# A change to a kernel

A Trainium2 kernel in raw Bass. Each change is traced through the code before it is run; then its result is given, and at the end why.

## The inputs

From the reference program:

~~~python
kernel_name = 'mk_seq_postln_d1_jaxref_r4_c0add1'
_drawn_inputs = setup_inputs
def setup_inputs(seed: int=0):
    np.random.seed(seed)
    _w = jnp.asarray
    def _L0_attn_setup():
        import jax, jax.numpy as jnp
        import numpy as np
        HIDDEN = 256
        STATE = 16
        BATCH = 4
        SEQ = 1024
        LN_EPS = 1e-05
        key = jax.random.key(seed)
        k_x, k_a, k_b, k_c, k_d = jax.random.split(key, 5)
        x = jax.random.normal(k_x, (BATCH, SEQ, HIDDEN), dtype=jnp.float32)
        A = jax.random.normal(k_a, (STATE, STATE), dtype=jnp.float32) * 0.1
        B = jax.random.normal(k_b, (STATE, HIDDEN), dtype=jnp.float32) * 0.1
        C = jax.random.normal(k_c, (HIDDEN, STATE), dtype=jnp.float32) * 0.1
        D = jax.random.normal(k_d, (HIDDEN, HIDDEN), dtype=jnp.float32) * 0.1
        gamma = jnp.ones((HIDDEN,), dtype=jnp.float32)
        beta = jnp.zeros((HIDDEN,), dtype=jnp.float32)
        return {'x': x, 'A': A, 'B': B, 'C': C, 'D': D, 'gamma': gamma, 'beta': beta}
    _L0_attn_in = _L0_attn_setup()
    def _L0_ffn_setup():
        import jax, jax.numpy as jnp
        import numpy as np
        BLOCK = 16
        _GRID = jnp.array([0.0, 0.5, 1.0, 1.5, 2.0, 3.0, 4.0, 6.0], dtype=jnp.float32)
        _MID = jnp.array([0.25, 0.75, 1.25, 1.75, 2.5, 3.5, 5.0], dtype=jnp.float32)
        def fp4_quant_dequant(x):
            shape = x.shape
            xb = x.reshape(shape[:-1] + (shape[-1] // BLOCK, BLOCK))
            scale = jnp.max(jnp.abs(xb), axis=-1, keepdims=True) / 6.0
            scale = jnp.maximum(scale, jnp.float32(1e-12))
            xn = xb / scale
            idx = jnp.searchsorted(_MID, jnp.abs(xn))
            q = _GRID[idx] * jnp.sign(xn) * scale
            return q.reshape(shape)
        def fp4_linear(x, w):
            xq = fp4_quant_dequant(x)
            wq = fp4_quant_dequant(w)
            return jnp.einsum('bsk,nk->bsn', xq, wq)
        key = jax.random.key(seed)
        k1, k2, k3, k4 = jax.random.split(key, 4)
        H, I = (256, 704)
        x = jax.random.normal(k1, (4, 1024, H), dtype=jnp.float32)
        w_gate = jax.random.normal(k2, (I, H), dtype=jnp.float32) * 0.02
        w_up = jax.random.normal(k3, (I, H), dtype=jnp.float32) * 0.02
        w_down = jax.random.normal(k4, (H, I), dtype=jnp.float32) * 0.02
        return {'x': x, 'w_gate': w_gate, 'w_up': w_up, 'w_down': w_down}
    _L0_ffn_in = _L0_ffn_setup()
    _d = {'L0_attn_x': _L0_attn_in['x'], 'L0_attn_A': _L0_attn_in['A'], 'L0_attn_B': _L0_attn_in['B'], 'L0_attn_C': _L0_attn_in['C'], 'L0_attn_D': _L0_attn_in['D'], 'L0_attn_gamma': _L0_attn_in['gamma'], 'L0_attn_beta': _L0_attn_in['beta'], 'L0_ffn_w_gate': _L0_ffn_in['w_gate'], 'L0_ffn_w_up': _L0_ffn_in['w_up'], 'L0_ffn_w_down': _L0_ffn_in['w_down']}
    _x0 = _d['L0_attn_x']
    _d['L0_attn_x'] = jax.random.normal(jax.random.fold_in(jax.random.key(seed), 1), (4, 2048, 256), dtype=_x0.dtype)
    del _x0
    return _d
def setup_inputs(seed=0):
    import zlib
    import numpy as np
    out = dict(_drawn_inputs(seed))
    spreads = {'L0_attn_gamma': (1.0, 0.2), 'L0_attn_beta': (0.0, 0.1)}
    factors = {}
    for name, (base, spread) in spreads.items():
        noise = np.random.default_rng([zlib.crc32(name.encode()), seed]).standard_normal(out[name].shape)
        drawn = base * np.exp(spread * noise) if base else spread * noise
        out[name] = jnp.asarray(drawn.astype(out[name].dtype))
    for name, factor in factors.items():
        out[name] = (out[name] * factor).astype(out[name].dtype)
    return out
~~~

## The kernel

This version passes the check below. Parts that the changes do not touch are left out, as marked.

~~~python
from contextlib import ExitStack
import concourse.bass as bass
from concourse import mybir
F32 = mybir.dt.float32
F32R = mybir.dt.float32r
ALU = mybir.AluOpType
ACT = mybir.ActivationFunctionType
AX_X = mybir.AxisListType.X
P = 128
CHUNK = 8
SUPER = 8
BLOCK = 16
# ... lines 13 to 18 left out
def ssm_fp4_ffn(nc, x, A, B, C, D, gamma, beta, w_gate, w_up, w_down, out):
    BATCH, SEQ, H = x.shape
    N = A.shape[0]
    FF = w_gate.shape[0]
    KH = H // P
# ... lines 24 to 27 left out
    SPB = CPB // SUPER
# ... lines 29 to 35 left out
    FB = FF // BLOCK
    FH = FF // 2
    GU = 2 * FF
    KD = [0, 128, 256, 384, 512, 640]
    REST = FF - KD[-1]
    KDA = 3
    NKD = len(KD)
    assert CHUNK * N == P and SUPER == CHUNK and SUPERS == P and BATCH == 4 and CPB == 2 * P
    assert H == 2 * P and FF == 704 and 2 * GU // P == 22
    WG_ROWS = GU // P
    W_COLS = WG_ROWS * H + KH * FF
    W_PIECES = [(0, 3 * H), (3 * H, 3 * H), (6 * H, 3 * H), (9 * H, 2 * H),
                (WG_ROWS * H, FF), (WG_ROWS * H + FF, FF)]
    W_GROUPS = [(0, "gu", 0, 2), (1, "gu", 2, 2), (1, "gu", 4, 2), (2, "gu", 6, 2), (2, "gu", 8, 1),
# ... lines 50 to 61 stand in the diff
            return ctx.enter_context(nc.sbuf_tensor(name, shape, dt))
        def bank(name):
            return ctx.enter_context(nc.psum_tensor(name, [P, 512], F32))
        def sem(name):
            return ctx.enter_context(nc.semaphore(name))
        ident = sb("ident", [P, P])
        neg_half = sb("neg_half", [P, 1])
# ... lines 69 to 76 left out
        wdHi = sb("wdHi", [P, NKD, H], F32R)
        wdLo = sb("wdLo", [P, NKD, H], F32R)
# ... lines 79 to 83 left out
        dRaw = sb("dRaw", [P, KH, H])
        cRaw = sb("cRaw", [P, KH, N])
# ... lines 86 to 103 left out
        class Region:
            def __init__(self, at, end):
                self.at, self.end = at, end
            def view(self, width):
                at = self.at
                self.at += width
# ... lines 110 to 135 stand in the diff
        htLo = sb("htLo", [P, 2, NKD, P], F32R)
        stTile = sb("stTile", [P, RING, P], F32R)
# ... lines 138 to 146 left out
        gu = ctx.enter_context(nc.psum_tensor("gu", [P, 3 * 512], F32))
        yb = bank("yb")
# ... lines 149 to 151 left out
        amH = gu[:, GU:GU + FB]
        xt = turned[:, 0:H]
        ht = turned[:, H:H + NKD * P]
        db = turned[:, 512:512 + H]
# ... lines 156 to 162 stand in the diff
        fFirst = turned[:, 512:512 + CPB]
        fLater = grid[:, 1024 - CPB:1024]
# ... lines 165 to 171 stand in the diff
        s_glo = sem("s_glo"); s_dT = sem("s_dT"); s_dDone = sem("s_dDone")
        s_pw = sem("s_pw"); s_pwc = sem("s_pwc"); s_g = sem("s_g"); s_gc = sem("s_gc")
        s_xt = sem("s_xt"); s_xth = sem("s_xth"); s_xtl = sem("s_xtl")
        s_loc = sem("s_loc"); s_last = sem("s_last"); s_wzero = sem("s_wzero"); s_wtwice = sem("s_wtwice")
        s_link = [sem(f"s_link{b}") for b in range(BATCH)]; s_linkc = [sem(f"s_linkc{b}") for b in range(BATCH)]
        s_ldn = [sem(f"s_ldn{r}") for r in range(RING)]
        s_pt = sem("s_pt"); s_ph = sem("s_ph"); s_pl = sem("s_pl")
        s_st_ps = sem("s_st_ps"); s_sthi = sem("s_sthi"); s_states = sem("s_states")
        s_wam = sem("s_wam"); s_wxn = sem("s_wxn"); s_wm = sem("s_wm"); s_wg = sem("s_wg")
# ... lines 181 to 206 left out
        def run(eng, ops):
            for step in range(TILES + max(lag for _, lag in ops)):
                for op, lag in ops:
                    if 0 <= step - lag < TILES:
                        op((step - lag) // CHUNK, (step - lag) % CHUNK)
        def done(h, m):
# ... lines 213 to 221 stand in the diff
            first = 0 if what == "dA" else KDA
            return ((wdLo if low else wdHi)[:, first:first + KDA, k * P:(k + 1) * P],
                    src[:, 0:KDA * P].rearrange("p (c k) -> p c k", k=P))
        def as_f32(ap):
            return ap.bitcast(F32)
# ... lines 227 to 233 stand in the diff
            return enter[0:rows, b * SPB:(b + 1) * SPB]
        def f_bank(b):
            return fLater if b else fFirst
        def chain_bank(b):
            return chainLater if b else chainFirst
# ... lines 239 to 245 stand in the diff
        @block.sync
        def _(sp):
            def load_x(h):
                if h >= 2:
# ... lines 250 to 259 stand in the diff
            part = FF - full * P
            rows3 = W_PIECES[0][1] // H
            def gate_rows(a, b):
                return w_gate[a * P:b * P, :].rearrange("(r p) k -> p r k", p=P)
            sp.dma_start(wg[:, 0:rows3, :], gate_rows(0, rows3)).then_inc(s_wload[0], 16)
            load_x(1)
            sp.dma_start(wg[:, rows3:full, :], gate_rows(rows3, full)).then_inc(s_wload[1], 16)
            sp.dma_start(wg[0:part, full, :], w_gate[full * P:FF, :]).then_inc(s_wload[1], 16)
            sp.dma_start(wg[part:P, full, :], w_up[0:P - part, :]).then_inc(s_wload[1], 16)
            sp.dma_start(wg[:, full + 1:WG_ROWS, :],
                         w_up[P - part:FF, :].rearrange("(r p) k -> p r k", p=P)).then_inc(s_wload[2], 16)
            sp.dma_start(wX[:, WG_ROWS * H:].rearrange("p (r k) -> p r k", k=FF),
                         w_down.rearrange("(r p) k -> p r k", p=P)).then_inc(s_wload[3], 16)
            sp.dma_start(gamma_b[:, :], gamma.unsqueeze(0).to_broadcast([P, H])).then_inc(s_bcast, 16)
            sp.dma_start(beta_b[:, :], beta.unsqueeze(0).to_broadcast([P, H])).then_inc(s_bcast, 16)
            sp.wait_ge(s_dDone, 2)
# ... lines 276 to 289 stand in the diff
                if tile >= TILES:
                    return
                if k >= RING:
                    sp.wait_ge(s_pt, k - RING + 1)
                sp.dma_start(xNext[:, k % RING, :], x_v[tile // CHUNK, :, tile % CHUNK, :]).then_inc(s_ldn[k % RING], 16)
            def load_states(h, m):
                tile = h * CHUNK + m
                slot, j, col = place(tile)
                r = m % RING
                rows = slice(N * (CHUNK - 1 - j), N * (CHUNK - j))
                sp.wait_ge(s_states, tile // PER_BATCH + 1)
# ... lines 301 to 307 stand in the diff
                if tile >= RING:
                    sp.wait_ge(s_xb, done(h, m - RING))
                sp.dma_start(xTile[:, r, :], x_v[h, :, j, :]).then_inc(s_ldx[r], 16)
                if tile >= RING:
                    sp.wait_ge(s_y, done(h, m - RING))
                load_states(h, m)
            def store(h, m):
                j, r = m % CHUNK, m % RING
                sp.wait_ge(s_out, done(h, m))
# ... lines 317 to 321 left out
        def _(pool):
# ... lines 323 to 335 left out
            def w_norm(k):
                at, n = W_PIECES[k]
                b0, nb = at // BLOCK, n // BLOCK
                pool.wait_ge(s_wam, k + 1)
                nc.gpsimd.tensor_tensor(blocks(wX[:, at:at + n]), blocks(wX[:, at:at + n]),
                                        each_block(wAm[:, 0, b0:b0 + nb], nb), ALU.mult).then_inc(s_wxn, 1)
            def w_scale(k):
                at, n = W_PIECES[k]
                b0, nb = at // BLOCK, n // BLOCK
                pool.wait_ge(s_wg, k + 1)
                nc.gpsimd.tensor_tensor(blocks(wM[:, at:at + n]), blocks(wM[:, at:at + n]),
                                        each_block(wAm[:, 1, b0:b0 + nb], nb), ALU.mult).then_inc(s_wq, 1)
                if at >= WG_ROWS * H:
                    half = (at - WG_ROWS * H) // FF
                    pool.wait_ge(s_wq, k + 1)
# ... lines 351 to 368 stand in the diff
                nc.gpsimd.tensor_tensor(xb[:, r, :], xTile[:, r, :], beta_b[:, :], ALU.add).then_inc(s_xb, 1)
            def rstd(src, dst, ready, signal):
                def op(h, m):
                    j = m % CHUNK
                    pool.wait_ge(ready, done(h, m))
                    nc.gpsimd.tensor_tensor(dst[:, j:j + 1], src[:, j:j + 1], neg_half[:, :], ALU.pow).then_inc(signal, 1)
# ... lines 375 to 387 left out
            def h_scale(h, m):
# ... lines 389 to 392 left out
                nc.gpsimd.tensor_tensor(hTail[:, m % 2, :].rearrange("p (a b k) -> p a b k", a=2, k=BLOCK),
                                        blocks(hq[:, m % 2, KD[-1]:FF]).unsqueeze(1).to_broadcast([P, 2, nb, BLOCK]),
                                        each_block(hSc[:, m % 4, FB - nb:], nb).unsqueeze(1).to_broadcast([P, 2, nb, BLOCK]),
                                        ALU.mult).then_inc(s_qh, 1)
            pow1 = rstd(ve1t, rs1, s_ve1, s_pow1)
# ... lines 398 to 404 stand in the diff
                act.wait_ge(s_pw, k)
                nc.scalar.copy(dst, pwBank[0:N, cols[0]:cols[1]].rearrange("p (a n) -> p a n", n=N)).then_inc(s_pwc, 1)
            def powers(e):
                if e == 0:
                    power_copy(1, power[:, 1:2, :], (0, N))
                    power_copy(1, qRev[:, CHUNK - 1:CHUNK, :], (0, N))
                    return
                power_copy(e + 1, power[:, 2 * e:2 * e + 2, :], (0, 2 * N))
                if e == LOG_C:
                    power_copy(e + 1, sRev[:, SUPER - 1:SUPER, :], (N, 2 * N))
                if e <= LOG_C + LOG_S:
                    rev, e0 = (qRev, e) if e <= LOG_C else (sRev, e - LOG_C)
                    n_new = 2 ** (e0 - 1)
                    power_copy(e + 1, rev[:, CHUNK - 2 ** e0:CHUNK - n_new, :], (2 * N, (2 + n_new) * N))
            def g_hi():
# ... lines 420 to 431 stand in the diff
                at, n = W_PIECES[k]
                act.wait_ge(s_wxn, k + 1)
                nc.scalar.activation(wM[:, at:at + n], wX[:, at:at + n], ACT.Abs, scale=MAGIC).then_inc(s_wm, 1)
            def w_hi(g):
                act.wait_ge(s_wt, g + 1)
# ... lines 437 to 443 stand in the diff
                if b >= 2:
                    for r in range(RING):
                        act.wait_ge(s_ld[r], 3 * 16 * (b - 1) * PER_BATCH // RING)
# ... lines 447 to 497 stand in the diff
                nc.scalar.activation(junk, yb[:, 0:H], ACT.Square, scale=1.0 / 16.0,
                                     accum_out=ms1[:, j:j + 1]).then_inc(s_sq1, 1)
            def plus_eps(src, dst, scale, ready, signal):
# ... lines 501 to 530 left out
            def next_hi(h, m):
# ... lines 532 to 536 left out
                nc.scalar.copy(xHi[:, slot, t, :, col:col + P],
                               xp.rearrange("p (c k) -> p c k", c=KH)).then_inc(s_ph, 1)
            def x_hi(h, m):
                act.wait_ge(s_tx, done(h, m))
                nc.scalar.copy(xtHi[:, m % 2, :, :].rearrange("p c k -> p (c k)"), xt).then_inc(s_xhi, 1)
            def silu_gate(h, m):
                act.wait_ge(s_gate, done(h, m))
                nc.scalar.activation(silu[:, m % 2, :], gu[:, 0:FF], ACT.Silu).then_inc(s_silu, 1)
            def h_abs(h, m):
                tile = h * CHUNK + m
# ... lines 547 to 553 stand in the diff
                act.wait_ge(s_t, done(h, m))
                nc.scalar.copy(htHi[:, m % 2, :, :].rearrange("p c k -> p (c k)"), ht).then_inc(s_hi, 1)
            ve1 = plus_eps(ms1, ve1t, 1.0, s_sq1, s_ve1)
            ve2 = plus_eps(ss2, ve2t, 1.0 / H, s_sq2, s_ve2)
            ve3 = plus_eps(ss3, ve3t, 1.0 / H, s_sq3, s_ve3)
            nm2 = neg_mean(sum2, nm2t, s_x1p, s_nm2)
            nm3 = neg_mean(sum3, nm3t, s_r, s_nm3)
            sq2 = spread(x1p, RING, nm2t, ss2, s_nm2, s_sq2)
# ... lines 562 to 574 left out
            def norm3(h, m):
                j, r = m % CHUNK, m % RING
                tile = h * CHUNK + m
                if tile >= RING:
                    act.wait_ge(s_st[r], done_dma(h, m - RING))
                act.wait_ge(s_nr3, done(h, m))
                nc.scalar.activation(outTile[:, r, :], x1[:, j, :], ACT.Identity, bias=nr3t[:, j:j + 1],
                                     scale=rs3[:, j:j + 1]).then_inc(s_out, 1)
# ... lines 583 to 590 stand in the diff
                dve_own[0] += 1
                ins.then_inc(s_dve, 1)
# ... lines 593 to 609 left out
            def w_scales(k):
                at, n = W_PIECES[k]
                b0, nb = at // BLOCK, n // BLOCK
                am, sc, up_ = (wAm[:, q, b0:b0 + nb] for q in range(3))
                for q, (first, count) in enumerate(((0, 1), (1, 3), (2, 1), (4, 1))):
                    if k == first:
                        dve.wait_ge(s_wload[q], 16 * count)
                own(nc.vector.tensor_reduce(am, blocks(wX[:, at:at + n]), AX_X, ALU.max, apply_absolute_value=True))
                nc.vector.tensor_scalar(sc, am, SIXTH, MIN_SCALE, ALU.mult, ALU.max)
                own(nc.vector.tensor_scalar(up_, am, SIXTH_UP, MIN_SCALE, ALU.mult, ALU.max))
                nc.vector.reciprocal(am, up_).then_inc(s_wam, 1)
            def w_round(k):
                at, n = W_PIECES[k]
                wx, wm = wX[:, at:at + n], wM[:, at:at + n]
                dve.wait_ge(s_wm, k + 1)
                own(nc.vector.scalar_tensor_tensor(out=wx, in0=wm, scalar=LEAST, in1=wx, op0=ALU.max, op1=ALU.add))
                nc.vector.scalar_tensor_tensor(out=wm, in0=wm, scalar=LEAST, in1=wx, op0=ALU.max,
                                               op1=ALU.subtract, reverse1=True).then_inc(s_wg, 1)
            def w_lo(g):
                dve.wait_ge(s_whi, g + 1)
                hi, _ = w_target(g, 0)
                dst, src = w_target(g, 1)
                nc.vector.tensor_tensor(dst, src, as_f32(hi), ALU.subtract).then_inc(s_wlo, 1)
            def link(b, k):
                to = chain_bank(b)
                mine = carry[:, b, :]
                dve.wait_ge(s_link[b], k + 1)
                if k == 0:
                    ins = nc.vector.tensor_copy(entering(b), to)
                elif k == 1:
                    dve.wait_ge(s_last, b + 1)
                    ins = nc.vector.tensor_tensor(mine[:, 1:], to[0:N, :], last_chunks(SUPER - 1), ALU.add)
                elif k < ROUNDS + 2:
                    d = 2 ** (k - 2)
                    ins = nc.vector.tensor_tensor(mine[:, 1 + d:], mine[:, 1 + d:], to[0:N, 0:SPB - d], ALU.add)
                else:
                    ins = nc.vector.tensor_tensor(entering(b), entering(b), to, ALU.add)
                ins.then_inc(s_linkc[b], 1)
            def states_lo(b):
                dve.wait_ge(s_sthi, b + 1)
# ... lines 650 to 656 stand in the diff
            def g_lo():
                dve.wait_ge(s_gc, 1)
                nc.vector.tensor_tensor(gLo[:, :, 0:P], gBank.rearrange("p (c k) -> p c k", c=KH),
# ... lines 660 to 712 stand in the diff
                    link(b, k)
            def states_rest(h, m):
                b, k = LINK_AT.get(h * CHUNK + m, (0, 0))
# ... lines 716 to 792 left out
            def add_x1(h, m):
                j = m % CHUNK
                dve.wait_ge(s_dn, done(h, m))
                nc.vector.scalar_tensor_tensor(out=x1[:, j, :], in0=db, scalar=1.0, in1=x1[:, j, :],
                                               op0=ALU.mult, op1=ALU.add,
# ... lines 798 to 804 stand in the diff
            def d_and_c():
                for c in range(KH):
                    for k in range(KH):
                        ins = nc.tensor.transpose(dBank[:, c * H + k * P:c * H + (k + 1) * P],
                                                  dRaw[:, k, c * P:(c + 1) * P], ident[:, :])
                ins.then_inc(s_dT, 1)
                for k in range(KH):
                    ins = nc.tensor.transpose(cBank[0:N, k * P:(k + 1) * P], cRaw[:, k, :], ident[:, :])
                ins.then_inc(s_dT, 1)
# ... lines 814 to 818 left out
            def powers(e):
                pe.wait_ge(s_pwc, copies[0])
                if e == 0:
                    nc.tensor.transpose(pwBank[0:N, 0:N], aRaw[:, :], ident[0:N, 0:N]).then_inc(s_pw, 1)
                    copies[0] += 2
                    return
                nc.tensor.matmul(pwBank[0:N, 0:N], pwT(e - 1), pw(e - 1), start=True, stop=True)
                ins = nc.tensor.matmul(pwBank[0:N, N:2 * N], pw(e - 1), pwT(e - 1), start=True, stop=True)
                copies[0] += 1
                if e == LOG_C:
                    copies[0] += 1
                if e <= LOG_C + LOG_S:
                    rev, e0 = (qRev, e) if e <= LOG_C else (sRev, e - LOG_C)
                    n_new = 2 ** (e0 - 1)
                    ins = nc.tensor.matmul(pwBank[0:N, 2 * N:(2 + n_new) * N], pw(e - 1),
                                           rev[:, CHUNK - n_new:CHUNK, :].rearrange("p a n -> p (a n)"),
                                           start=True, stop=True)
                    copies[0] += 1
# ... lines 837 to 843 stand in the diff
                                           start=True, stop=True)
                ins.then_inc(s_g, 1)
            def x_transposes(u):
                h, t = u // 4, 2 * (u % 4)
# ... lines 848 to 855 stand in the diff
                ins.then_inc(s_xt, 1)
            def w_transposes(g):
# ... lines 858 to 865 stand in the diff
                        ins = nc.tensor.transpose(to[:, q * P:(q + 1) * P], wM[:, at:at + P], ident[:, :])
                else:
                    for q, row in enumerate(KD[:KDA] if what == "dA" else KD[KDA:]):
                        at = WG_ROWS * H + k * FF + row
                        if row + P <= FF:
                            ins = nc.tensor.transpose(to[:, q * P:(q + 1) * P], wM[:, at:at + P], ident[:, :])
                            continue
                        pe.wait_ge(s_wtwice, k + 1)
                        ins = nc.tensor.transpose(to[:, q * P:(q + 1) * P], wTwice[:, k, :], ident[:, :])
                ins.then_inc(s_wt, 1)
            def split_products(to, terms, first=True, last=True, skip=False):
                passes = [(l, r) for (lh, ll), (rh, rl) in terms for l, r in ((lh, rh), (lh, rl), (ll, rh))]
                for q, (l, r) in enumerate(passes):
                    ins = nc.tensor.matmul(to, l, r, start=(first and q == 0), stop=(last and q == len(passes) - 1),
                                           skip_group_check=skip)
                return ins
# ... lines 882 to 896 stand in the diff
                to = chain_bank(b)
                mine = carry[:, b, :]
                if k == 0:
                    pe.wait_ge(s_last, b + 1)
                    pe.wait_ge(s_pwc, copies[0])
                    for c in range(SUPER - 1):
                        ins = nc.tensor.matmul(to, flat(sRev[:, 2 + c:2 + c + SUPER, :]), last_chunks(c),
                                               start=(c == 0), stop=(c == SUPER - 2))
                    ins.then_inc(s_link[b], 1)
# ... lines 906 to 915 left out
                else:
                    pe.wait_ge(s_qpad, 16 * SUPER)
                    cols = f_bank(b).rearrange("p (s c) -> p s c", c=SUPER)
                    for c in range(SUPER):
# ... lines 920 to 978 stand in the diff
                slot, t, col = place(tile)
                pe.wait_ge(s_ld[r], 3 * done_dma(h, m))
                if tile >= 1:
# ... lines 982 to 988 stand in the diff
                                             (dHi[:, c, :], dLo[:, c, :])) for c in range(KH)],
                               first=False).then_inc(s_y, 1)
            def next_turn(h, m):
                step = h * CHUNK + m
# ... lines 993 to 995 left out
                pe.wait_ge(s_ldn[k % RING], 16 * (k // RING + 1))
                pe.wait_ge(s_x1p, step)
# ... lines 998 to 1016 left out
            def x_turn(h, m):
# ... lines 1018 to 1023 left out
                for c in range(KH):
                    ins = nc.tensor.transpose(xt[:, c * P:(c + 1) * P], xm[:, m % 2, c * P:(c + 1) * P], ident[:, :])
                ins.then_inc(s_tx, 1)
            def ffn_up(k):
                first, last = GU_CUTS[k]
                def op(h, m):
# ... lines 1030 to 1032 left out
                    if k == 2 and tile + 4 in LINK_AT:
                        b, link_ = LINK_AT[tile + 4]
# ... lines 1035 to 1040 stand in the diff
                                         [((xtHi[:, m % 2, c, :], xtLo[:, m % 2, c, :]),
                                           (wguHi[:, c, first:last], wguLo[:, c, first:last])) for c in range(KH)])
                    if k >= 1:
                        ins.then_inc([s_gate, s_up][k - 1], 1)
                return op
            def h_turn(h, m):
# ... lines 1047 to 1057 left out
                for q, row in enumerate(KD):
                    rows = hq[:, m % 2, row:row + P] if q < NKD - 1 else hTail[:, m % 2, :]
                    ins = nc.tensor.transpose(ht[:, q * P:(q + 1) * P], rows, ident[:, :])
                ins.then_inc(s_t, 1)
            def ffn_down(h, m):
                tile = h * CHUNK + m
                pe.wait_ge(s_lo, done(h, m))
                if tile == 0:
                    pe.wait_ge(s_wzero, 3)
                split_products(db, [((htHi[:, m % 2, q, :], htLo[:, m % 2, q, :]), (wdHi[:, q, :], wdLo[:, q, :]))
                                    for q in range(NKD - 1)], last=False)
                nc.tensor.matmul(db, htHi[:, m % 2, NKD - 1, :], wdHi[:, NKD - 1, :], start=False, stop=False)
# ... lines 1070 to 1077 stand in the diff
def kernel(**inputs):
    import numpy as _np
# ... lines 1080 to 1095 left out
~~~

## The check

Each version is built for the chip and then run in the instruction-level simulator with its race detector on. The run must end, and the outputs must be finite and agree with the reference within bounds. A version can fail by a data race, a semaphore race, a deadlock, NaN or inf, wrong values, a read of memory that it has not written, or a refusal by the build. The simulator fills memory that was never written with NaN and refuses most reads of bytes that still belong to an earlier tile. The race detector takes semaphore waits and drains, with what follows from them, as order. Queue order serves between TensorE's matmuls and transposes, except in the row-tile case below; on another engine it does not order a compute instruction's write after an earlier compute instruction's read, whatever the distance. It also counts as data races, when nothing orders them, two engines on one PSUM bank and 32-partition quadrant, reads included; two matmuls from different row tiles of one tiling mode into one bank and quadrant; and two Pool instructions in which different Q7 cores both read or both write the same 16 partitions, the cores being counted from each operand's start partition. A wait on an engine's compute instruction covers its earlier compute instructions. Most reads of SBUF or PSUM bytes last written under another tensor's name are refused, padding included.

## Change 1, to the kernel above

~~~diff
--- before.py
+++ after.py
@@ -50,12 +50,14 @@
                 (3, "gu", 9, 2), (4, "dA", 0, 0), (4, "dB", 0, 0), (5, "dA", 1, 0), (5, "dB", 1, 0)]
     LINKS = ROUNDS + 4
     AHEAD = 2 * PER_BATCH
-    STATES_AT = {0: (1, range(0, 4)), 1: (1, range(4, CHUNK))}
-    LINK_AT = {3 + k: (1, k) for k in range(LINKS)}
+    STATES_AT = {1 + q: (1, (2 * q, 2 * q + 1)) for q in range(CHUNK // 2)}
+    LINK_AT = {5 + k: (1, k) for k in range(LINKS)}
     for b_ in range(2, BATCH):
         first_ = PER_BATCH * (b_ - 2) + 14
         STATES_AT.update({first_ + q: (b_, (2 * q, 2 * q + 1)) for q in range(CHUNK // 2)})
         LINK_AT.update({first_ + 5 + k: (b_, k) for k in range(LINKS)})
+    FIRST_AT = {q: (2 * CHUNK // 2 + q, 3 * CHUNK // 2 + q) for q in range(CHUNK // 2)}
+    GROUPS_AT = {0: (6, 7), 1: (8, 9)}
     RING = 4
     with ExitStack() as ctx:
         def sb(name, shape, dt=F32):
@@ -110,26 +112,26 @@
                 assert self.at <= self.end
                 return scratch[:, at:at + width]
         GATE_COLS = WG_ROWS * H
-        r_x = Region(0, GATE_COLS)
-        r_silu = Region(GATE_COLS, W_COLS)
-        r_h = Region(W_COLS, W_COLS + GATE_COLS)
-        r_out = Region(W_COLS + GATE_COLS, 2 * W_COLS)
-        r_in = Region(2 * W_COLS, 2 * W_COLS + 2 * CHUNK * H)
+        r_wx = Region(0, GATE_COLS)
+        r_wxd = Region(GATE_COLS, W_COLS)
+        r_wm = Region(W_COLS, W_COLS + GATE_COLS)
+        r_wmd = Region(W_COLS + GATE_COLS, 2 * W_COLS)
+        r_raw = Region(2 * W_COLS, 2 * W_COLS + 2 * CHUNK * H)
         def ring(region, n, width):
             return region.view(n * width).rearrange("p (b k) -> p b k", b=n)
-        x1 = ring(r_x, CHUNK, H)
-        xq = ring(r_x, 2, H)
-        junk = r_x.view(H)
-        silu = ring(r_silu, 2, FF)
-        hx = ring(r_h, 2, FF)
-        hq = ring(r_h, 2, FF)
-        outTile = ring(r_out, RING, H)
-        hTail = ring(r_out, 2, P)
-        xm = ring(r_in, 2, H)
-        x1p = ring(r_in, RING, H)
-        xb = ring(r_in, RING, H)
-        xTile = ring(r_in, RING, H)
-        hSc, hRc = (ring(r_in, 4, FB) for _ in range(2))
+        x1 = ring(r_wx, CHUNK, H)
+        xq = ring(r_wx, 2, H)
+        junk = r_wx.view(H)
+        hSc, hRc = (ring(r_wxd, 4, FB) for _ in range(2))
+        xm = ring(r_wm, 2, H)
+        x1p = ring(r_wm, RING, H)
+        xb = ring(r_wm, RING, H)
+        silu = ring(r_wmd, 2, FF)
+        hx = ring(r_raw, 2, FF)
+        hq = ring(r_raw, 2, FF)
+        outTile = ring(r_raw, RING, H)
+        hTail = ring(r_raw, 2, P)
+        xTile = sb("xTile", [P, RING, H])
         xtHi = sb("xtHi", [P, 2, KH, P], F32R)
         xtLo = sb("xtLo", [P, 2, KH, P], F32R)
         htHi = sb("htHi", [P, 2, NKD, P], F32R)
@@ -156,7 +158,7 @@
         hm = grid[:, 0:FF]
         pwBank = gu[:, 0:512]
         gBank = gu[:, 512:512 + KH * P]
-        xtBank = [yb, gu[:, 1024:1536]]
+        xtBank = [yb, gu[:, 1024:1536], gu[:, 512:1024], gu[:, 1024:1536]]
         dBank = turned[:, 512:1024]
         cBank = turned[:, 0:512]
         wbanks = [turned[:, 0:512], grid[:, 512:1024], grid[:, 0:512]]
@@ -165,7 +167,7 @@
         chainFirst = gu[:, 0:SPB]
         chainLater = gu[:, GU + FB:GU + FB + SPB]
         xp = yb[:, H:2 * H]
-        s_small = sem("s_small"); s_bcast = sem("s_bcast")
+        s_small = sem("s_small"); s_draw = sem("s_draw"); s_bcast = sem("s_bcast")
         s_wload = [sem(f"s_wload{q}") for q in range(4)]
         s_xload = [sem("s_xload0"), sem("s_xload1")]
         s_const = sem("s_const"); s_qpad0 = sem("s_qpad0"); s_qpad = sem("s_qpad"); s_cstack = sem("s_cstack"); s_pad = sem("s_pad")
@@ -213,9 +215,11 @@
             return h * CHUNK + (m + 1)
         def done_dma(h, m):
             return h * (16 * CHUNK // RING) + 16 * (m // RING + 1)
+        def w_bank(g):
+            return wbanks[g % 3] if g < 6 else wbanks[2 * (g % 2)]
         def w_target(g, low):
             _, what, k, n = W_GROUPS[g]
-            src = wbanks[g % 3]
+            src = w_bank(g)
             if what == "gu":
                 dst = (wguLo if low else wguHi)[:, :, k * P:(k + n) * P].rearrange("p c (r k) -> p r c k", k=P)
                 return dst, src[:, 0:n * KH * P].rearrange("p (r c k) -> p r c k", r=n, c=KH)
@@ -227,7 +231,11 @@
         def xt_target(u, to):
             h, t = u // 4, 2 * (u % 4)
             return (to[:, h // 2, t:t + 2, :, h % 2 * P:(h % 2 + 1) * P],
-                    xtBank[u % 2][:, :].rearrange("p (t c k) -> p t c k", t=2, c=KH))
+                    xt_bank(u).rearrange("p (t c k) -> p t c k", t=2, c=KH))
+        def xt_bank(u):
+            return (xtBank[u % 2] if u < 2 * CHUNK // 2 else xtBank[2 + u // 4 % 2])[:, :]
+        def xt_count(u):
+            return u + 1 if u < CHUNK else CHUNK + 2 * (u % 4) + u // 4 % 2 + 1
         def last_chunks(c):
             return fLast[:, :].rearrange("p (s c) -> p s c", c=SUPER)[:, :, c]
         def entering(b, rows=P):
@@ -239,7 +247,7 @@
         def place(tile):
             return tile // PER_BATCH % 2, tile % CHUNK, tile // CHUNK % 2 * P
         def states_by(step):
-            return sum(len(ts) for p_, (_, ts) in STATES_AT.items() if p_ <= step) // CHUNK
+            return CHUNK // 2 + sum(p_ <= step for p_ in STATES_AT)
         def batches_by(step):
             return 1 + sum(k == LINKS - 1 for p_, (_, k) in LINK_AT.items() if p_ <= step)
         block = ctx.enter_context(nc.Block())
@@ -250,10 +258,10 @@
                     sp.wait_ge(s_xt, 4 * (h - 1))
                 sp.dma_start(xRaw[:, h % 2, :], x_v[h].rearrange("p t d -> p (t d)")).then_inc(s_xload[h % 2], 16)
             with nc.allow_non_contiguous_dma("small operands"):
+                sp.dma_start(dRaw[:, :, :], D.rearrange("(k p) d -> p k d", p=P)).then_inc(s_draw, 16)
+                sp.dma_start(cRaw[:, :, :], C.rearrange("(k p) n -> p k n", p=P)).then_inc(s_draw, 16)
                 sp.dma_start(aRaw[:, :], A).then_inc(s_small, 16)
                 sp.dma_start(bRaw[:, :], B).then_inc(s_small, 16)
-                sp.dma_start(cRaw[:, :, :], C.rearrange("(k p) n -> p k n", p=P)).then_inc(s_small, 16)
-                sp.dma_start(dRaw[:, :, :], D.rearrange("(k p) d -> p k d", p=P)).then_inc(s_small, 16)
             load_x(0)
             wg = wX[:, 0:WG_ROWS * H].rearrange("p (r k) -> p r k", k=H)
             full = FF // P
@@ -276,14 +284,14 @@
             sp.wait_ge(s_pad, 1)
             for q, part_ in enumerate((cHi, cLo, cHi)):
                 sp.dma_start(as_f32(cStack[N * q:N * q + N, :]), as_f32(part_)).then_inc(s_cstack, 16)
+            load_x(2)
+            load_x(3)
             sp.wait_ge(s_qpad0, 1)
             sp.wait_ge(s_gc, 1)
             for c in range(SUPER):
                 r = SUPER - 1 - c
                 sp.dma_start(qPad[N * r:N * r + N, c, :],
                              qRev[:, 0:CHUNK, :].rearrange("p a n -> p (a n)")).then_inc(s_qpad, 16)
-            load_x(2)
-            load_x(3)
             def load_next(h, m):
                 k = h * CHUNK + m
                 tile = AHEAD + k
@@ -301,7 +309,6 @@
                 for q, part_ in enumerate((statesHi, statesHi, statesLo)):
                     sp.dma_start(as_f32(stTile[N * q:N * q + N, r, :]),
                                  as_f32(part_[rows, slot, col:col + P])).then_inc(s_ld[r], 16)
-            sp.wait_ge(s_xt, 4 * 2 * 2)
             def load(h, m):
                 j, r = m % CHUNK, m % RING
                 tile = h * CHUNK + m
@@ -351,18 +358,31 @@
                     nc.gpsimd.tensor_copy(wTwice[:, half, :].rearrange("p (b k) -> p b k", b=2),
                                           wM[:, at + n - REST:at + n].unsqueeze(1).to_broadcast([P, 2, REST])
                                           ).then_inc(s_wtwice, 1)
-            for k in range(len(W_PIECES) + 1):
-                if k < len(W_PIECES):
-                    w_norm(k)
-                if k >= 1:
-                    w_scale(k - 1)
+            w_norm(0)
+            w_norm(1)
+            w_norm(2)
+            w_scale(0)
+            w_norm(3)
+            w_scale(1)
+            w_norm(4)
+            w_scale(2)
+            w_norm(5)
+            w_scale(3)
+            w_scale(4)
             pool.wait_ge(s_bcast, 32)
-            pool.wait_ge(s_wlo, len(W_GROUPS))
-            nc.gpsimd.tensor_copy(wdHi[REST:P, NKD - 1, :], as_f32(wdLo[REST:P, NKD - 1, :])).then_inc(s_wzero, 1)
-            nc.gpsimd.tensor_copy(wdLo[0:REST, NKD - 1, :], as_f32(wdHi[0:REST, NKD - 1, :])).then_inc(s_wzero, 1)
-            pool.wait_ge(s_wzero, 2)
-            nc.gpsimd.memset(as_f32(wdLo[REST:P, NKD - 1, :]), 0.0).then_inc(s_wzero, 1)
-            pool.wait_ge(s_wzero, 3)
+            pool.wait_ge(s_wlo, 6)
+            def last_weights(h, m):
+                tile = h * CHUNK + m
+                if tile == 0:
+                    w_scale(5)
+                if tile == 2:
+                    pool.wait_ge(s_wlo, len(W_GROUPS))
+                    pool.wait_ge(s_pow1, tile + 1)
+                    nc.gpsimd.tensor_copy(wdHi[REST:P, NKD - 1, :], as_f32(wdLo[REST:P, NKD - 1, :])).then_inc(s_wzero, 1)
+                    nc.gpsimd.tensor_copy(wdLo[0:REST, NKD - 1, :], as_f32(wdHi[0:REST, NKD - 1, :])).then_inc(s_wzero, 1)
+                    pool.wait_ge(s_wzero, 2)
+                    nc.gpsimd.memset(as_f32(wdLo[REST:P, NKD - 1, :]), 0.0).then_inc(s_wzero, 1)
+                    pool.wait_ge(s_wzero, 3)
             def add_beta(h, m):
                 r = m % RING
                 pool.wait_ge(s_ldx[r], done_dma(h, m))
@@ -398,7 +418,7 @@
             pow2 = rstd(ve2t, rs2, s_ve2, s_pow2)
             pow3 = rstd(ve3t, rs3, s_ve3, s_pow3)
             run(pool, [(h_norm, 6), (x_scale, 4), (pow3, 10), (add_beta, 0), (x_norm, 3), (pow2, 2),
-                       (h_scale, 6), (pow1, 1)])
+                       (h_scale, 6), (pow1, 1), (last_weights, 1)])
         @block.scalar
         def _(act):
             def power_copy(k, dst, cols):
@@ -420,12 +440,13 @@
                 act.wait_ge(s_g, 1)
                 nc.scalar.copy(gHi[:, :, 0:P], gBank.rearrange("p (c k) -> p c k", c=KH)).then_inc(s_gc, 1)
             act.wait_ge(s_const, 2)
-            act.wait_ge(s_small, 64)
+            nc.scalar.copy(ve1t[:, 0:1], neg_half[:, :])
+            act.wait_ge(s_small, 32)
             nc.scalar.copy(power[:, 0, :], aRaw[:, :]).then_inc(s_pwc, 1)
             nc.scalar.copy(qRev[:, CHUNK, :], ident[0:N, 0:N]).then_inc(s_pwc, 1)
             nc.scalar.copy(sRev[:, SUPER, :], ident[0:N, 0:N]).then_inc(s_pwc, 1)
             def x_hi_first(u):
-                act.wait_ge(s_xt, u + 1)
+                act.wait_ge(s_xt, xt_count(u))
                 dst, src = xt_target(u, xHi)
                 nc.scalar.copy(dst, src).then_inc(s_xth, 1)
             def w_abs(k):
@@ -437,7 +458,7 @@
                 dst, src = w_target(g, 0)
                 nc.scalar.copy(dst, src).then_inc(s_whi, 1)
             def last_states(b):
-                act.wait_ge(s_loc, b + 1)
+                act.wait_ge(s_loc, CHUNK // 2 * (b + 1))
                 nc.scalar.copy(fLast[:, :], f_bank(b)[0:N, :]).then_inc(s_last, 1)
             def states_hi(b):
                 act.wait_ge(s_st_ps, b + 1)
@@ -447,51 +468,44 @@
                 nc.scalar.copy(statesHi[:, b % 2, :], f_bank(b)).then_inc(s_sthi, 1)
             powers(0)
             powers(1)
+            powers(2)
+            powers(3)
             x_hi_first(0)
-            powers(2)
             x_hi_first(1)
-            powers(3)
+            powers(4)
+            g_hi()
+            powers(5)
             x_hi_first(2)
-            g_hi()
-            powers(4)
             x_hi_first(3)
-            powers(5)
-            w_abs(0)
             powers(6)
             x_hi_first(4)
             powers(7)
             x_hi_first(5)
+            w_abs(0)
             powers(8)
+            powers(9)
+            x_hi_first(6)
+            powers(10)
+            x_hi_first(7)
             w_abs(1)
-            x_hi_first(6)
-            powers(9)
-            x_hi_first(7)
-            powers(10)
+            w_abs(2)
             last_states(0)
-            w_abs(2)
+            w_abs(3)
             w_hi(0)
-            x_hi_first(8)
+            w_abs(4)
             w_hi(1)
-            x_hi_first(9)
-            w_abs(3)
             w_hi(2)
-            x_hi_first(10)
+            w_abs(5)
+            states_hi(0)
             w_hi(3)
-            x_hi_first(11)
-            states_hi(0)
-            w_abs(4)
             w_hi(4)
-            x_hi_first(12)
             w_hi(5)
-            x_hi_first(13)
-            w_abs(5)
-            w_hi(6)
-            x_hi_first(14)
-            w_hi(7)
-            x_hi_first(15)
-            w_hi(8)
-            w_hi(9)
-            act.wait_ge(s_wlo, len(W_GROUPS))
+            def first_rest(h, m):
+                tile = h * CHUNK + m
+                for g in GROUPS_AT.get(tile, ()):
+                    w_hi(g)
+                for u in FIRST_AT.get(tile, ()):
+                    x_hi_first(u)
             def mean_square(h, m):
                 j = m % CHUNK
                 act.wait_ge(s_y, done(h, m))
@@ -547,7 +561,7 @@
                 act.wait_ge(s_xnh, done(h, m))
                 if tile >= 1:
                     act.wait_ge(s_gh, done(h, m - 1))
-                act.wait_ge(s_loc, 1 + states_by(tile + 4))
+                act.wait_ge(s_loc, states_by(tile + 4))
                 act.wait_ge(s_states, batches_by(tile + 4))
                 nc.scalar.activation(hm, hx[:, m % 2, :], ACT.Abs, scale=MAGIC).then_inc(s_mh, 1)
             def h_hi(h, m):
@@ -583,8 +597,8 @@
             nr2 = mean_times_rstd(nm2t, rs2, nr2t, s_pow2, s_nr2)
             nr3 = mean_times_rstd(nm3t, rs3, nr3t, s_pow3, s_nr3)
             run(act, [(norm3, 10), (nm3, 8), (sq3, 8), (nr2, 2), (norm2, 2), (states_move, 1), (h_hi, 6), (h_abs, 5),
-                      (silu_gate, 4), (nm2, 1), (next_hi, 0), (x_hi, 3), (sq2, 1), (nr3, 9), (ve2, 1),
-                      (mean_square, 0), (x_abs, 2), (ve1, 0), (ve3, 8)])
+                      (next_hi, 0), (silu_gate, 4), (nm2, 1), (x_hi, 3), (sq2, 1), (nr3, 9), (ve2, 1),
+                      (mean_square, 0), (x_abs, 2), (ve1, 0), (ve3, 8), (first_rest, 0)])
         @block.vector
         def _(dve):
             def own(ins):
@@ -650,7 +664,7 @@
                 nc.vector.tensor_tensor(statesLo[:, b % 2, :], f_bank(b), as_f32(statesHi[:, b % 2, :]),
                                         ALU.subtract).then_inc(s_states, 1)
             def x_lo_first(u):
-                dve.wait_ge(s_xth, u + 1)
+                dve.wait_ge(s_xth, xt_count(u))
                 hi, _ = xt_target(u, xHi)
                 dst, src = xt_target(u, xLo)
                 nc.vector.tensor_tensor(dst, src, as_f32(hi), ALU.subtract).then_inc(s_xtl, 1)
@@ -660,53 +674,47 @@
                                         as_f32(gHi[:, :, 0:P]), ALU.subtract).then_inc(s_glo, 1)
             x_lo_first(0)
             x_lo_first(1)
+            g_lo()
+            x_lo_first(2)
+            x_lo_first(3)
             w_scales(0)
-            x_lo_first(2)
-            g_lo()
-            x_lo_first(3)
-            w_scales(1)
-            w_round(0)
             x_lo_first(4)
             x_lo_first(5)
-            w_round(1)
+            w_scales(1)
             x_lo_first(6)
             w_scales(2)
             x_lo_first(7)
+            w_round(0)
+            w_scales(3)
             link(0, 0)
+            link(0, 1)
+            w_scales(4)
+            w_round(1)
+            link(0, 2)
             w_lo(0)
-            link(0, 1)
-            x_lo_first(8)
+            link(0, 3)
+            link(0, 4)
             w_round(2)
-            link(0, 2)
+            link(0, 5)
             w_lo(1)
-            link(0, 3)
-            x_lo_first(9)
-            w_scales(3)
-            link(0, 4)
+            link(0, 6)
             w_lo(2)
-            link(0, 5)
-            x_lo_first(10)
+            link(0, 7)
+            w_scales(5)
             w_round(3)
-            link(0, 6)
+            states_lo(0)
             w_lo(3)
-            link(0, 7)
-            x_lo_first(11)
-            w_scales(4)
-            states_lo(0)
+            w_lo(4)
             w_round(4)
-            w_lo(4)
-            x_lo_first(12)
-            w_scales(5)
             w_lo(5)
-            x_lo_first(13)
             w_round(5)
-            w_lo(6)
-            x_lo_first(14)
-            w_lo(7)
-            x_lo_first(15)
-            w_lo(8)
-            w_lo(9)
             dve.wait_ge(s_bcast, 32)
+            def first_rest(h, m):
+                tile = h * CHUNK + m
+                for g in GROUPS_AT.get(tile, ()):
+                    w_lo(g)
+                for u in FIRST_AT.get(tile, ()):
+                    x_lo_first(u)
             def chain(h, m):
                 b, k = LINK_AT.get(h * CHUNK + m, (0, LINKS - 1))
                 if k < LINKS - 1:
@@ -798,7 +806,7 @@
                                                accum_out=sum3[:, j:j + 1]).then_inc(s_r, 1)
             run(dve, [(x_grid, 3), (scale_gamma, 1), (x_max, 2), (add_x, 1), (states_rest, 1), (x_scale, 2), (chain, 0),
                       (h_lo, 6), (x_recip, 2), (h_sum, 5), (next_lo, 0), (times_up, 4), (h_grid, 5), (x_lo, 3),
-                      (h_max, 4), (add_x1, 6), (h_scale, 4), (x_sum, 2), (h_recip, 4)])
+                      (h_max, 4), (add_x1, 6), (h_scale, 4), (x_sum, 2), (h_recip, 4), (first_rest, 1)])
         @block.tensor
         def _(pe):
             pe.wait_ge(s_const, 2)
@@ -837,7 +845,6 @@
                 ins.then_inc(s_pw, 1)
             def g_products():
                 pe.wait_ge(s_pwc, copies[0])
-                pe.wait_ge(s_dDone, 2)
                 for c in range(KH):
                     ins = nc.tensor.matmul(gBank[:, c * P:(c + 1) * P], bRaw[:, c * P:(c + 1) * P],
                                            qRev[:, 1:CHUNK + 1, :].rearrange("p a n -> p (a n)"),
@@ -848,8 +855,8 @@
                 if t == 0:
                     pe.wait_ge(s_xload[h % 2], 16 * (h // 2 + 1))
                 if u >= 2:
-                    pe.wait_ge(s_xtl, u - 1)
-                to = xtBank[u % 2]
+                    pe.wait_ge(s_xtl, xt_count(u) - 2)
+                to = xt_bank(u)
                 for q in range(2 * KH):
                     ins = nc.tensor.transpose(to[:, q * P:(q + 1) * P],
                                               xRaw[:, h % 2, (t * KH + q) * P:(t * KH + q + 1) * P], ident[:, :])
@@ -858,8 +865,8 @@
                 piece, what, k, n = W_GROUPS[g]
                 pe.wait_ge(s_wq, piece + 1)
                 if g >= 3:
-                    pe.wait_ge(s_wlo, g - 2)
-                to = wbanks[g % 3]
+                    pe.wait_ge(s_wlo, g - 2 if g < 6 else g - 1)
+                to = w_bank(g)
                 if what == "gu":
                     for q in range(n * KH):
                         at = k * H + q * P
@@ -882,15 +889,16 @@
             def chunk_states(b, positions):
                 pe.wait_ge(s_glo, 1)
                 if b < 2:
-                    pe.wait_ge(s_xtl, 4 * (2 * b + 1) + positions[-1] // 2 + 1)
+                    pe.wait_ge(s_xtl, xt_count(4 * (2 * b + 1) + positions[-1] // 2))
+                    pe.wait_ge(s_dDone if b == 0 else s_wlo, 2 if b == 0 else 5)
                 else:
+                    pe.wait_ge(s_states, b)
                     pe.wait_ge(s_pl, PER_BATCH * (b - 2) + CHUNK + positions[-1] + 1)
                 for t in positions:
                     ins = split_products(f_bank(b), [((gHi[:, c, N * t:N * t + P], gLo[:, c, N * t:N * t + P]),
                                                       (xHi[:, b % 2, t, c, :], xLo[:, b % 2, t, c, :]))
                                                      for c in range(KH)], first=(t == 0), last=(t == CHUNK - 1), skip=True)
-                if positions[-1] == CHUNK - 1:
-                    ins.then_inc(s_loc, 1)
+                ins.then_inc(s_loc, 1)
             def flat(ap):
                 return ap.rearrange("p a n -> p (a n)")
             def link(b, k):
@@ -920,59 +928,54 @@
                         ins = nc.tensor.matmul(cols[:, :, c], qPad[:, c, :], entering(b),
                                                start=False, stop=True, skip_group_check=True)
                     ins.then_inc(s_st_ps, 1)
-            pe.wait_ge(s_small, 64)
+            pe.wait_ge(s_draw, 32)
+            d_and_c()
+            pe.wait_ge(s_small, 32)
             powers(0)
-            d_and_c()
             powers(1)
+            powers(2)
+            powers(3)
             x_transposes(0)
-            powers(2)
             x_transposes(1)
-            powers(3)
+            powers(4)
+            g_products()
+            powers(5)
             x_transposes(2)
-            g_products()
-            powers(4)
             x_transposes(3)
-            powers(5)
             powers(6)
             x_transposes(4)
             powers(7)
-            chunk_states(0, (0, 1))
             x_transposes(5)
             powers(8)
+            powers(9)
+            x_transposes(6)
+            powers(10)
+            x_transposes(7)
+            chunk_states(0, (0, 1))
             chunk_states(0, (2, 3))
-            x_transposes(6)
-            powers(9)
             chunk_states(0, (4, 5))
-            x_transposes(7)
-            powers(10)
             chunk_states(0, (6, 7))
+            link(0, 0)
+            link(0, 1)
             w_transposes(0)
-            x_transposes(8)
-            link(0, 0)
+            link(0, 2)
+            link(0, 3)
+            link(0, 4)
             w_transposes(1)
-            link(0, 1)
-            x_transposes(9)
-            link(0, 2)
+            link(0, 5)
             w_transposes(2)
-            link(0, 3)
-            x_transposes(10)
-            link(0, 4)
-            w_transposes(3)
-            link(0, 5)
-            x_transposes(11)
             link(0, 6)
             link(0, 7)
             link(0, 8)
+            w_transposes(3)
             w_transposes(4)
-            x_transposes(12)
             w_transposes(5)
-            x_transposes(13)
-            w_transposes(6)
-            x_transposes(14)
-            w_transposes(7)
-            x_transposes(15)
-            w_transposes(8)
-            w_transposes(9)
+            def first_rest(h, m):
+                tile = h * CHUNK + m
+                for g in GROUPS_AT.get(tile, ()):
+                    w_transposes(g)
+                for u in FIRST_AT.get(tile, ()):
+                    x_transposes(u)
             def layer(h, m):
                 r = m % RING
                 tile = h * CHUNK + m
@@ -982,7 +985,7 @@
                     pe.wait_ge(s_x1p, done(h, m - 1))
                     pe.wait_ge(s_pl, min(tile, TILES - AHEAD))
                 else:
-                    pe.wait_ge(s_xtl, 4 * 4)
+                    pe.wait_ge(s_xtl, CHUNK)
                     pe.wait_ge(s_cstack, 48)
                 nc.tensor.matmul(yb[:, 0:H], stTile[:, r, :], cStack[:, :], start=True, stop=False)
                 split_products(yb[:, 0:H], [((xHi[:, slot, t, c, col:col + P], xLo[:, slot, t, c, col:col + P]),
@@ -1035,6 +1038,7 @@
                         pe.wait_ge(s_linkc[b], min(link_ + 1, LINKS - 1))
                     if tile == 0:
                         pe.wait_ge(s_wlo, len(W_GROUPS))
+                        pe.wait_ge(s_xtl, 2 * CHUNK)
                     if tile >= 1:
                         pe.wait_ge([s_silu, s_h, s_hsc][k], done(h, m - 1))
                     ins = split_products(gu[:, first:last],
@@ -1070,8 +1074,8 @@
                 nc.tensor.matmul(db, htLo[:, m % 2, NKD - 1, :], wdLo[:, NKD - 1, :], start=False,
                                  stop=True).then_inc(s_dn, 1)
             gu0, gu1, gu2 = (ffn_up(k) for k in range(3))
-            run(pe, [(h_turn, 6), (chain, 0), (gu1, 4), (next_turn, 0), (gu2, 4), (x_turn, 3), (layer, 0), (ffn_down, 6),
-                     (next_states, 0), (gu0, 3)])
+            run(pe, [(h_turn, 6), (chain, 0), (gu1, 4), (next_turn, 0), (gu2, 4), (x_turn, 3), (layer, 0), (first_rest, 0),
+                     (ffn_down, 6), (next_states, 0), (gu0, 3)])
 _INS = ['L0_attn_x', 'L0_attn_A', 'L0_attn_B', 'L0_attn_C', 'L0_attn_D', 'L0_attn_gamma', 'L0_attn_beta',
         'L0_ffn_w_gate', 'L0_ffn_w_up', 'L0_ffn_w_down']
 _OUTS = [((4, 2048, 256), 'float32')]
~~~

### Trace

1. Hunks in diff order.
 - STATES_AT / LINK_AT: batch 1 states move to steps 1 to 4, its links to steps 5 onward. FIRST_AT and GROUPS_AT are new.
 - Regions: the loop rings are re-laid over `scratch`; `xTile` becomes its own tensor.
 - xtBank: two more entries, gu[512:1024] and gu[1024:1536]. `s_draw` is new.
 - w_bank, xt_bank, xt_count, states_by: new bank choice and counts.
 - SP: D and C load first on `s_draw`; load_x(2) and load_x(3) precede qPad; the wait `s_xt, 4 * 2 * 2` goes.
 - Pool: weight order; `last_weights` at lag 1.
 - ACT: prologue order; `first_rest` at lag 0, last in its list; next_hi is moved up.
 - DVE: prologue order; `first_rest` at lag 1, last in its list.
 - PE: prologue order; chunk_states waits and its s_loc increment; `first_rest` at lag 0 after layer; gu waits for `s_xtl, 2 * CHUNK`.

2. Does the new layout fit? GATE_COLS = 11*256 = 2816 and KH*FF = 1408. r_wx: 2048+512+256 = 2816, full. r_wxd: 2*4*44 = 352 of 1408. r_wm: 512+1024+1024 = 2560 of 2816. r_wmd: silu 1408, full. r_raw: 1408+1408+1024+256 = 4096, full. The asserts hold. `xTile` adds 4 KiB per partition; the whole SBUF sum cannot be formed from the printed lines.

3. Are the overlaid bytes free? xb (over gate wM) is written by Pool after `pool.wait_ge(s_wlo, 6)`; groups 0 to 5 are exactly the gate groups, so their transposes are over. junk (over gate wX) is written by ACT after w_hi(5), whose s_wt covers w_scale(3) and so w_round(3). silu (over down wM) waits for s_gate, which PE raises after the group 9 transposes of step 1. hx lies on xRaw; its producer at step 4 follows PE's transposes of steps 0 to 3. These close.

4. load_x with h=2 needs s_xt 4, and h=3 needs s_xt 8. PE issues x_transposes(0..7) in the prologue, before link(0, 8), the first reader of qPad. So placing the qPad DMAs behind load_x(3) forms no cycle. The removed s_xt 16 wait protected xTile on xRaw; xTile is now separate.

5. Do the counts fit the new order? FIRST_AT: q=0 gives (8, 12), q=1 (9, 13), q=2 (10, 14), q=3 (11, 15). xt_count: 8 gives 9, 12 gives 10, 9 gives 11, 13 gives 12, 10 gives 13, 14 gives 14, 11 gives 15, 15 gives 16. This equals the issue order. Each transpose waits for s_xtl at count-2, the earlier user of its bank; u=12 waits for 8, which covers u=7 in gu[1024:1536]. u=8 takes gu[512:1024], formerly gBank, whose last reader g_lo is covered by the s_glo wait in chunk_states. Correct.

6. Groups: g6 uses turned[0:512], g7 grid[0:512], g8 turned, g9 grid. g6 waits for s_wlo 5, g7 for 6, g8 for 7 and g9 for 8. g3 (turned) and g5 (grid[0:512]) are thus finished in time. g8 needs s_wq 6, from w_scale(5) in Pool's step 1; ahead of it there stand add_beta for tile 1 and pow1 for tile 0, which need only earlier work. No cycle. Batch 1 states in grid[768:1024] wait for s_wlo 5, after g4, the last user of grid[512:1024].
7. chunk_states now raises s_loc four times a batch. last_states(0) waits for 4*(0+1) = 4. states_by gives 4 plus the passed STATES_AT entries: at step 4 it is 8. It agrees.

8. Now the loop's waits. `run` executes an op of lag L on tile step-L, in list order. PE's list ends `(first_rest, 0), (ffn_down, 6), (next_states, 0), (gu0, 3)`. At PE step 3:
 - x_turn for tile 0 and layer for tile 3.
 - first_rest for tile 3: transposes u=11 (s_xtl 13) and u=15 (s_xtl 14).
 - next_states, positions 4 and 5: s_xtl xt_count(14) = 14.
 - gu0 for tile 0: `if tile == 0:` stands at op level, outside `if k == 2`, so it executes `pe.wait_ge(s_xtl, 2 * CHUNK)`, i.e. 16.
 The counts 13 and 14 come from DVE's first_rest for tile 2 at DVE step 3. What precedes it there (x_lo for tile 0 and the like) depends on PE's x_turn for tile 0, which is ahead of first_rest. So PE reaches gu0.

9. Who supplies s_xtl 15 and 16? x_lo_first(11) and x_lo_first(15), in DVE's first_rest for tile 3. Lag 1 puts that at DVE step 4, and it is the last op of the list. ACT's side is not the obstacle: x_hi_first(15) is at ACT step 3, behind ops that need x_turn for tile 0 and layer for tile 3.

10. What precedes first_rest at DVE step 4? `(times_up, 4)`, `(h_max, 4)`, `(h_scale, 4)` and `(h_recip, 4)`, all for tile 0. times_up consumes the up half in gu and silu for tile 0. Its own wait line is left out, but the value depends on printed producers: silu_gate waits `s_gate, done(h, m)`, which is raised by gu1 for tile 0, and s_up by gu2 for tile 0. Both are at PE step 4, after gu0 of step 3 on PE's queue. `(x_lo, 3)` for tile 1 likewise depends on x_hi's `s_tx, done(h, m)` = 2, from x_turn for tile 1 at PE step 4.

11. Could another line break the loop? x_lo_first(11) and (15) appear nowhere else; DVE's prologue now ends with u=7 and w_lo(5). DVE handles its queue in order, as the Trainium skill's TensorE page says of ACT and DVE (strict FIFO), so first_rest cannot pass times_up. PE matmuls start in program order, and a wait stops what is queued behind it. The cycle is closed: gu0(0) on PE waits for s_xtl 16; x_lo_first(15) stands behind times_up(0) on DVE; times_up(0) needs gu1 and gu2 for tile 0, behind gu0(0) on PE. At that point s_xtl stays at 14.

12. Would it differ if only gu1 and gu2 carried that wait? They are the very producers of times_up(0), so the cycle would remain. The fault lies in DVE's place for tile 3 of first_rest.

13. Weighing: the cycle is fixed by program order and occurs on every schedule at loop steps 3 and 4. A PSUM bank conflict around the groups now inside the loop is only possible, through left-out lines. The forecast is that PE and DVE stop for ever in the first tiles.

Verdict before the run: it deadlocks (chance of passing: 4 in 100).

### Result

The version deadlocked.

~~~text
DeadlockException: Deadlock detected!
simulate(): machine quiescent with 42 timeline(s) still parked — deadlock:
  core 0 I-137: parked on SemWait { wait: SyncWait { sync_type: semaphore, id: 140, ant_name: Some("s_pt"), wait_mode: sem_ge_imm, wait_value: Some(4), wait_reg: None }, receive_overhead_ns: 0 }
  core 0 I-2033: parked on SemWait { wait: SyncWait { sync_type: semaphore, id: 140, ant_name: Some("s_pt"), wait_mode: sem_ge_imm, wait_value: Some(4), wait_reg: None }, receive_overhead_ns: 8 }
  core 0 I-4696: parked on SemWait { wait: SyncWait { sync_type: semaphore, id: 141, ant_name: Some("s_ph"), wait_mode: sem_ge_imm, wait_value: Some(4), wait_reg: None }, receive_overhead_ns: 7 }
[cut]
~~~

## Trying a fix

Steps 8 to 11 found it. The waits for `s_pt` 4 and `s_ph` 4 are likely `load_next` or `next_hi`, and `next_lo`, which would stop DVE step 4 even before `times_up`. `x_lo_first(15)` must precede both; lag 0 ends DVE step 3 with it.

~~~diff
--- before.py
+++ after.py
@@ -807,5 +807,5 @@
             run(dve, [(x_grid, 3), (scale_gamma, 1), (x_max, 2), (add_x, 1), (states_rest, 1), (x_scale, 2), (chain, 0),
                       (h_lo, 6), (x_recip, 2), (h_sum, 5), (next_lo, 0), (times_up, 4), (h_grid, 5), (x_lo, 3),
-                      (h_max, 4), (add_x1, 6), (h_scale, 4), (x_sum, 2), (h_recip, 4), (first_rest, 1)])
+                      (h_max, 4), (add_x1, 6), (h_scale, 4), (x_sum, 2), (h_recip, 4), (first_rest, 0)])
         @block.tensor
         def _(pe):
~~~

DVE's `first_rest` for tile 3 then needs only ACT step 3 and PE's `first_rest` of step 3, which stands ahead of `gu0`, so `s_xtl` reaches 16. Counts stay the same. `w_lo(9)` also moves ahead of `x_recip` for tile 0. The risk is a wait in a left-out line, or a PSUM or overlay race in the new layout that the deadlock hid. Chance of passing: 80 in 100.

The patched version passed the check.

The run confirms that the deadlock is gone and that no race or wrong value shows; the patched version was not run on a chip. The patch cures the fault. The prologue stays short; DVE gives up one step of slack before it waits for ACT. "needs only ACT step 3 and PE's `first_rest`" is too narrow: `x_lo` for tile 0, ahead in DVE's queue, needs PE's `x_turn`, which also stands ahead of `gu0` for tile 0. The parked ops were guessed from left-out lines, and "likely" says so.

## Why change 1 failed

The rule, from the code and from the in-order queues of the Trainium skill's TensorE page: no wait may need an increment that is queued behind an op which needs the waiter's later work. Before the change, DVE made all sixteen subtractions ahead of its loop, and `layer` for tile 0 waited for `s_xtl, 4 * 4`, so nothing of the loop stood before them. A chip would hang too.

The trace in hindsight. The verdict is right, and steps 8, 9 and 11 hold. Step 10 is incomplete: it lists `times_up` and the other tile 0 ops but passes over `next_lo`, earlier in the same list, where DVE is likely parked. Its own cycle would close as well.

The passing run of the patched version settles, for the simulator and with the subtractions one step earlier, the space total of step 2 and the bank doubt of step 13.

To carry over. When prologue work moves into a lagged loop, find for each count that another engine waits on the step and list position of its last increment, and check that nothing ahead of it in that queue needs what the waiter issues afterwards.
